# A change to a kernel

A Trainium2 kernel in raw Bass. Each change is traced through the code before it is run; then its result is given, and at the end why.

## The inputs

From the reference program:

~~~python
kernel_name = 'mk_gnn_ffn_d2_gnn_r32_20dd61'
~~~

The reference program's inputs, by name, type and shape:

~~~text
x: float32 [3125, 256]
src: int32 [53125]
dst: int32 [53125]
edge_attr_4: float32 [53125, 4]
edge_attr_8: float32 [53125, 8]
node_vec1: float32 [3125, 1]
L0_gnn_eps: float32 [1]
L0_gnn_W1: float32 [256, 512]
L0_gnn_b1: float32 [512]
L0_gnn_W2: float32 [512, 256]
L0_gnn_b2: float32 [256]
L0_gnn_gamma: float32 [256]
L0_gnn_beta: float32 [256]
L0_ffn_gate_w: float32 [256, 16]
L0_ffn_gate_b: float32 [16]
L0_ffn_w1: float32 [16, 256, 512]
L0_ffn_b1: float32 [16, 512]
L0_ffn_w2: float32 [16, 512, 256]
L0_ffn_b2: float32 [16, 256]
L0_ffn_gamma: float32 [256]
L0_ffn_beta: float32 [256]
L1_gnn_sc_w0: float32 [64, 64]
L1_gnn_sc_w1: float32 [64, 64]
L1_gnn_lin1_w0: float32 [64, 64]
L1_gnn_lin1_w1: float32 [64, 64]
L1_gnn_fc_w1: float32 [8, 64]
L1_gnn_fc_w2: float32 [64, 256]
L1_gnn_lin2_w00: float32 [64, 64]
L1_gnn_lin2_w01: float32 [64, 64]
L1_gnn_lin2_w10: float32 [64, 64]
L1_gnn_lin2_w11: float32 [64, 64]
L1_ffn_W1: float32 [256, 1024]
L1_ffn_b1: float32 [1024]
L1_ffn_Wg: float32 [1024, 8]
L1_ffn_bg: float32 [8]
L1_ffn_Wd: float32 [8, 1024, 256]
L1_ffn_bd: float32 [8, 256]
~~~

## The kernel

This version passes the check below. Parts that the changes do not touch are left out, as marked.

~~~python
from contextlib import ExitStack
import math
import concourse.bass as bass
from concourse import mybir
N, D = 3125, 256
E = 53125
P = 125
T = N // P
G = 5
NG = T // G
W = G * P
CUTS = [(0, 313), (313, W)]
# ... lines 13 to 19 left out
SLOTS = 8
NEB = -(-NEB // SLOTS) * SLOTS
TOK = 128
EPS = 1e-5
# ... lines 24 to 30 left out
F32, BF16, I32, U32 = mybir.dt.float32, mybir.dt.bfloat16, mybir.dt.int32, mybir.dt.uint32
ALU, ACT, AX = mybir.AluOpType, mybir.ActivationFunctionType, mybir.AxisListType
ds = bass.ds
# ... lines 34 to 37 left out
class Phase:
    spent = []
    def __init__(self, nc, name):
        self.nc, self.name, self.ctx, self.taken = nc, name, ExitStack(), []
# ... lines 42 to 51 left out
    def sb(self, name, shape, dt=F32):
        return self.ctx.enter_context(self.nc.sbuf_tensor(f"{self.name}_{name}", shape, dt))
    def ps(self, name, shape, dt=F32):
        return self.ctx.enter_context(self.nc.psum_tensor(f"{self.name}_ps_{name}", shape, dt))
    def sem(self, name):
        self.taken.append(self.nc.alloc_semaphore(f"{self.name}_{name}"))
        return self.taken[-1]
    def sems(self, name, n):
        return [self.sem(f"{name}{j}") for j in range(n)]
def load_inputs(nc, k):
    with Phase(nc, "load") as ph:
        rows = ph.sb("rows", [VEC_ROWS, 128])
        iota_i = ph.sb("iota_i", [128, N], I32)
        ps_cols = ph.ps("cols", [128, 128])
        loaded, zeroed, made = ph.sem("loaded"), ph.sem("zeroed"), ph.sem("made")
        cols_ready, copied = ph.sem("cols_ready"), ph.sem("copied")
# ... lines 68 to 70 left out
        def _(sp):
# ... lines 72 to 76 left out
            def vec(row, a):
                n = a.shape[-1] // 128 if len(a.shape) == 1 else a.shape[0] * a.shape[1] // 128
                src = a.rearrange("(r c) -> r c", c=128) if len(a.shape) == 1 else a.rearrange("e (r c) -> (e r) c", c=128)
                load(rows[row:row + n, :], src)
# ... lines 81 to 86 left out
            load(k.x_sb[0:P, :, :], k.x.rearrange("(t p) d -> p t d", p=P))
            load(k.gate_b[:, :], k.L0_ffn_gate_b.partition_broadcast(128))
            load(k.bg[:, :], k.L1_ffn_bg.partition_broadcast(128))
# ... lines 90 to 96 left out
        def _(pool):
            pool.memset(k.ident[:, :], 0.0).then_inc(zeroed, 1)
# ... lines 99 to 102 left out
            pool.iota(iota_i[:, :], pattern=[[1, N]], base=0, channel_multiplier=0).then_inc(made, 1)
            pool.wait_ge(zeroed, 3)
            pool.affine_select(out=k.ident[:, :], in_=k.ident[:, :], compare_op=ALU.not_equal, fill=1.0, base=0,
                               pattern=[[-1, 128]], channel_multiplier=1).then_inc(made, 1)
            pool.affine_select(out=k.below[:, :], in_=k.below[:, :], compare_op=ALU.is_gt, fill=0.0, base=-OFF,
                               pattern=[[1, VALS]], channel_multiplier=-1).then_inc(made, 1)
            pool.affine_select(out=k.tri[:, :], in_=k.tri[:, :], compare_op=ALU.is_gt, fill=0.0, base=0,
                               pattern=[[1, 128]], channel_multiplier=-1).then_inc(made, 1)
        @block.tensor
        def _(pe):
            pe.wait_ge(loaded, count)
            pe.wait_ge(made, 6)
# ... lines 115 to 120 stand in the diff
            dve.tensor_copy(k.iota[:, :], iota_i[:, :]).then_inc(copied, 1)
            dve.wait_ge(loaded, count)
# ... lines 123 to 128 stand in the diff
        self.std, self.rstd = ph.sb("ln_std", [128, G]), ph.sb("ln_rstd", [128, G])
        self.stats_done, self.mv_done = ph.sem("ln_stats_done"), ph.sem("ln_mv_done")
        self.std_done, self.rstd_done = ph.sem("ln_std_done"), ph.sem("ln_rstd_done")
        self.out_done, self.gate = ph.sem("ln_out_done"), ph.sem("ln_gate")
def ln_vector(dve, ln, i, source, target):
    for j in range(G):
        dve.bn_stats(ln.stats[0:P, j, :], source(j)).then_inc(ln.stats_done, 1)
    dve.wait_ge(ln.stats_done, i * G + G)
    pass_on(dve, ln.gate)
    for j in range(G):
        dve.bn_aggr(ln.mv[0:P, j, :], ln.stats[0:P, j, :]).then_inc(ln.mv_done, 1)
    dve.wait_ge(ln.std_done, i + 1)
    dve.wait_ge(ln.mv_done, i * G + G)
    dve.reciprocal(ln.rstd[0:P, :], ln.std[0:P, :]).then_inc(ln.rstd_done, 1)
    dve.wait_ge(ln.rstd_done, i + 1)
    for j in range(G):
        dve.tensor_scalar(target(j), source(j), ln.mv[0:P, j, 0:1], ln.rstd[0:P, j:j + 1],
                          ALU.subtract, ALU.mult).then_inc(ln.out_done, 1)
def ln_scalar(act, k, ln, i):
    act.wait_ge(ln.mv_done, i * G + G)
# ... lines 149 to 173 stand in the diff
            return held.enter_context(nc.sbuf_tensor(f"edges_{name}", shape, dt))
        e = Kept()
        e.rec = sb("rec", [128, EC, REC])
        e.onehot = sb("onehot", [128, ER, T, EG], BF16)
        e.cum = sb("cum", [128, ER + 1, T * EG], BF16)
        e.base = sb("base", [128, T * EG])
        e.unsorted = sb("unsorted", [128, 1], I32)
        count_edges(nc, k, e)
        place_edges(nc, k, e)
def count_edges(nc, k, e):
    BG = T * EG
    chunks = [(c, min(128, BG - c)) for c in range(0, BG, 128)]
    with Phase(nc, "count") as ph:
# ... lines 187 to 193 left out
        ps_tot = ph.ps("tot", [128, len(chunks)])
        ps_base = ph.ps("base", [128, BG])
        ps_falls = ph.ps("falls", [128, 1])
        dst_in, next_in, other_in = ph.sem("dst_in"), ph.sem("next_in"), ph.sem("other_in")
        step = ph.sem("step")
# ... lines 199 to 210 left out
        def _(act):
# ... lines 212 to 215 left out
            act.activation(e.rec[0:P, :, 0:8], ea8[0:P, :, :], ACT.Copy).then_inc(fields, 1)
            act.activation(e.rec[0:P, :, 8:12], ea4[0:P, :, :], ACT.Copy).then_inc(fields, 1)
# ... lines 218 to 222 left out
        def _(pe):
# ... lines 224 to 226 left out
            for c, (at, n) in enumerate(chunks):
# ... lines 228 to 235 left out
        def _(dve):
            done = [0]
            def chain(ins):
                done[0] += 1
                ins.then_inc(step, 1)
                dve.wait_ge(step, done[0])
# ... lines 242 to 271 left out
def place_edges(nc, k, e):
    BG = T * EG
    with Phase(nc, "place") as ph:
# ... lines 275 to 286 left out
        step, rank_step = ph.sem("step"), ph.sem("rank_step")
        rank_ready, rank_read, staged = ph.sem("rank_ready"), ph.sem("rank_read"), ph.sem("staged")
        scattered = ph.sems("scattered", G)
        tail_made, stored, tail_stored, gate = ph.sem("tail_made"), ph.sem("stored"), ph.sem("tail_stored"), ph.sem("gate")
# ... lines 291 to 328 left out
        def _(dve):
# ... lines 330 to 351 left out
            done = [0]
            def chain(ins):
                done[0] += 1
                ins.then_inc(step, 1)
                dve.wait_ge(step, done[0])
# ... lines 357 to 384 left out
def row(buf, at, lo=0, hi=None, parts=P):
    return buf[0:parts, ds(at, 1), lo:hi].rearrange("p o d -> p (o d)")
def node_ids(k, tile):
    return k.iota[:, ds(tile * P, P)].unsqueeze(1).to_broadcast([128, 2, P])
def sum_neighbours(nc, k):
    with Phase(nc, "sum") as ph:
        rec = [ph.sb(f"rec{s}", [128, 2, REC]) for s in range(SLOTS)]
        got = [[ph.sb(f"got{s}{u}", [128, D]) for u in range(2)] for s in range(SLOTS)]
        onehot = [ph.sb(f"onehot{s}", [128, 2, P]) for s in range(SLOTS)]
# ... lines 394 to 396 left out
        masked, gate = ph.sem("masked"), ph.sem("gate")
# ... lines 398 to 455 left out
def gin_mlp(nc, k):
    HID = 512
    HC = HID // 128
    with Phase(nc, "gin") as ph:
# ... lines 460 to 462 left out
        hid = ph.sb("hid", [128, HC, W])
        h2 = ph.sb("h2", [128, 2, NG, W])
        stats = ph.sb("stats", [128, 2, 2 * NG, 6])
        mv, std, rstd = ph.sb("mv", [128, 2, 2]), ph.sb("std", [128, 2]), ph.sb("rstd", [128, 2])
        scale, shift = ph.sb("scale", [128, 2]), ph.sb("shift", [128, 2])
        bn = ph.sb("bn", [128, 2, W])
        ps_t = [ph.ps(f"t{s}", [128, 2, 128]) for s in range(2)]
        ps_h = [ph.ps(f"h{s}", [128, 512]) for s in range(4)]
        w_in = ph.sem("w_in")
        h_made, turned, kept = ph.sem("h_made"), ph.sem("turned"), ph.sem("kept")
        hid_sum, hid_made, out_sum, out_made = ph.sem("hid_sum"), ph.sem("hid_made"), ph.sem("out_sum"), ph.sem("out_made")
        step, bn_std = ph.sem("step"), ph.sem("bn_std")
        bn_made, bn_turned, x_made, gate = ph.sem("bn_made"), ph.sem("bn_turned"), ph.sem("x_made"), ph.sem("gate")
# ... lines 476 to 481 left out
        def _(dve):
# ... lines 483 to 495 left out
            done = [4 * NG]
            def chain(ins):
                done[0] += 1
                ins.then_inc(step, 1)
                dve.wait_ge(step, done[0])
# ... lines 501 to 520 left out
        def _(act):
            with act.Fori(0, NG) as i:
# ... lines 523 to 527 left out
                for c, (a, b) in enumerate(CUTS):
                    for m in range(HC):
# ... lines 530 to 532 left out
                        act.activation(hid[:, m, a:b], ps_h[(c * HC + m) % 4][:, 0:b - a], ACT.Relu,
                                       bias=k.cols[:, GNN_B1 + m:GNN_B1 + m + 1]).then_inc(hid_made, 1)
# ... lines 535 to 582 left out
class Experts:
    def __init__(self, nc, ctx, name, n, picks, hid, own_w1):
        self.name, self.n, self.picks, self.hid, self.own_w1 = name, n, picks, hid, own_w1
        self.cols = T * picks
        self.blocks = (N * picks + n * (TOK - 1)) // TOK
        self.blocks += -self.blocks % 4
        def sb(what, shape, dt=F32):
            return ctx.enter_context(nc.sbuf_tensor(f"{name}_{what}", shape, dt))
        self.onehot = sb("onehot", [128, n, self.cols], BF16)
        self.prob = sb("prob", [128, self.cols])
        self.slot_i = sb("slot_i", [128, self.cols], I32)
        self.block_expert = sb("block_expert", [128, self.blocks], I32)
        self.rows = nc.dram_tensor(f"{name}_rows", [self.blocks * TOK, D], F32, kind="Internal").ap()
        self.results = nc.dram_tensor(f"{name}_results", [self.blocks * TOK, D], F32, kind="Internal").ap()
def pick_slots(nc, k, m):
# ... lines 598 to 601 left out
    with Phase(nc, f"{m.name}_slots") as ph:
# ... lines 603 to 615 left out
        step, zero_made, zero_stored = ph.sem("step"), ph.sem("zero_made"), ph.sem("zero_stored")
# ... lines 617 to 644 left out
        def _(dve):
            done = [0]
            def chain(ins):
                done[0] += 1
                ins.then_inc(step, 1)
                dve.wait_ge(step, done[0])
# ... lines 651 to 688 left out
        staged, gate = ph.sem("staged"), ph.sem("gate")
# ... lines 690 to 714 left out
def run_experts(nc, k, m, w1_dram, w2_dram, bias_row, function):
    HC = m.hid // 128
    S = 4
    with Phase(nc, f"{m.name}_run") as ph:
# ... lines 719 to 723 left out
        hid = [ph.sb(f"hid{b}", [128, HC, TOK]) for b in range(2)]
        res = [ph.sb(f"res{s}", [128, D]) for s in range(S)]
        HB = HC // 4
        ps_t = [ph.ps(f"t{b}", [128, 2, TOK]) for b in range(2)]
        ps_h = [[ph.ps(f"h{b}{c}", [128, 4, TOK]) for c in range(HB)] for b in range(2)]
        ps_r = [ph.ps(f"r{b}", [128, D]) for b in range(2)]
        w1_in, w2_in, rows_in, stored = (ph.sems(x, S) for x in ("w1_in", "w2_in", "rows_in", "stored"))
        turned, kept, hid_sum, hid_made, res_sum, res_made = (
            ph.sem(x) for x in ("turned", "kept", "hid_sum", "hid_made", "res_sum", "res_made"))
        gate = ph.sem("gate")
# ... lines 734 to 756 left out
        def _(pe):
# ... lines 758 to 761 left out
            def hidden(n, i, s, b, banks_used=True):
                pe.wait_ge(kept, n + 1)
                if m.own_w1:
                    landed(w1_in, i, s)
                if banks_used:
                    pe.wait_ge(hid_made, n - 1)
                for c in range(HC):
                    for q in range(2):
                        last = pe.matmul(ps_h[b][c // 4][:, c % 4, :], w1[s % n_w1][:, q, c * 128:(c + 1) * 128],
                                         rows_t[b][:, q, :], start=(q == 0), stop=(q == 1))
                    if c % 4 == 3:
                        last.then_inc(hid_sum, 1)
            def result(n, i, s, b, bank_used=True):
                landed(w2_in, i, s)
                pe.wait_ge(hid_made, n + 1)
# ... lines 777 to 781 left out
            def turn(i, first=False):
                for s in range(S):
# ... lines 784 to 787 left out
                    if not first or s >= 2:
                        pe.wait_ge(kept, n - 1)
                    for q in range(2):
                        last = pe.transpose(ps_t[b][:, q, :], rows[s][:, q * 128:(q + 1) * 128], k.ident[:, :])
                    last.then_inc(turned, 1)
                    if not first or s >= 2:
                        result(n - 2, i, s - 2, b, bank_used=not first)
# ... lines 795 to 797 left out
            hidden(m.blocks - 1, turns - 1, S - 1, 1)
# ... lines 799 to 801 left out
        def _(act):
            def turn(i, first=False):
                for s in range(S):
                    n, b = i * S + s, s % 2
                    e = act.value_load(m.block_expert[0:1, ds(n, 1)], min_val=0, max_val=m.n - 1) if m.own_w1 else 0
                    if not first or s >= 2:
                        act.wait_ge(res_sum, n - 1)
                    for c in range(HC):
                        if c % 4 == 0:
                            act.wait_ge(hid_sum, n * HB + c // 4 + 1)
                            pass_on(act, gate)
                        last = act.activation(hid[b][:, c, :], ps_h[b][c // 4][:, c % 4, :], function,
                                              bias=k.cols[:, ds(bias_row + c + e * HC, 1)] if m.own_w1 else
                                              k.cols[:, bias_row + c:bias_row + c + 1])
                    last.then_inc(hid_made, 1)
# ... lines 817 to 820 left out
        def _(dve):
            def finish(n, i, s, b, slot_used=True):
                dve.wait_ge(res_sum, n + 1)
                if slot_used:
                    dve.wait_ge(stored[s % S], i * 16 - (16 if s < 0 else 0))
                dve.tensor_copy(res[s % S][:, :], ps_r[b][:, :]).then_inc(res_made, 1)
            def turn(i, first=False, second=False):
                for s in range(S):
                    n, b = i * S + s, s % 2
                    dve.wait_ge(turned, n + 1)
                    dve.tensor_copy(rows_t[b][:, :, :], ps_t[b][:, :, :]).then_inc(kept, 1)
# ... lines 832 to 839 left out
        @block.gpsimd
        def _(pool):
            with pool.Fori(0, turns) as i:
                for s in range(S):
                    n = i * S + s
                    pool.wait_ge(res_made, n + 1)
                    pass_on(pool, gate)
# ... lines 847 to 926 stand in the diff
        ln = LayerNorm(ph)
        bias = ph.sb("bias", [m.n, D])
        idx_st = ph.sb("idx_st", [128, G, K], I32)
        got = ph.sb("got", [128, G, K, D])
        mix, mix_w = ph.sb("mix", [128, G, m.n, K]), ph.sb("mix_w", [128, G, m.n])
        mix_t = ph.sb("mix_t", [m.n, G, P])
        z, zn = ph.sb("z", [128, G, D]), ph.sb("zn", [128, G, D])
        ps_m = [ph.ps(f"m{s}", [128, 128]) for s in range(2)]
        ps_b = [ph.ps(f"b{s}", [128, D]) for s in range(2)]
# ... lines 936 to 939 left out
        bias_sum, z_made, zn_made, stored, gate = (ph.sem(x) for x in ("bias_sum", "z_made", "zn_made", "stored", "gate"))
# ... lines 941 to 943 left out
        def _(sp):
            sp.dma_start(bias[:, :], bias_dram).then_inc(bias_in, 16)
            if not norm:
                sp.wait_ge(zn_made, T)
                sp.dma_start(k.out.rearrange("(t p) d -> p t d", p=P), k.x_sb[0:P, :, :]).then_inc(stored, 16)
                sp.wait_ge(stored, 16)
        @block.gpsimd
        def _(pool):
            with pool.Fori(0, NG) as i:
                for j in range(G):
                    pool.wait_ge(idx_made, i * G + j + 1)
                    pass_on(pool, gate)
                    for q in range(K):
                        pool.indirect_dma_start(got[0:P, j, q, :], None, m.results,
                                                bass.IndirectOffsetOnAxis(ap=idx_st[0:P, j, q:q + 1].bitcast(U32), axis=0))\
                            .then_inc(got_in[j], 16)
        @block.vector
        def _(dve):
            with dve.Fori(0, NG) as i:
                for j in range(G):
                    dve.tensor_copy(idx_st[0:P, j, :], m.slot_i[0:P, ds((i * G + j) * K, K)]).then_inc(idx_made, 1)
                for j in range(G):
                    cols = ds((i * G + j) * K, K)
                    dve.tensor_tensor(mix[0:P, j, :, :], m.onehot[0:P, :, cols],
                                      m.prob[0:P, cols].unsqueeze(1).to_broadcast([P, m.n, K]), ALU.mult).then_inc(mix_made, 1)
                dve.wait_ge(mix_made, i * G + G)
                pass_on(dve, gate)
                for j in range(G):
                    dve.tensor_reduce(mix_w[0:P, j, :], mix[0:P, j, :, :], AX.X, ALU.add).then_inc(mixed, 1)
                for j in range(G):
                    base = row(k.xn_sb if norm else k.x_sb, i * G + j)
                    dve.wait_ge(bias_sum, i * G + j + 1)
                    pass_on(dve, gate)
                    dve.tensor_tensor(z[0:P, j, :], ps_b[j % 2][0:P, :], base, ALU.add).then_inc(z_made, 1)
                    dve.wait_ge(got_in[j], (i + 1) * 16 * K)
                    for q in range(K):
                        dve.wait_ge(z_made, (i * G + j) * ZS + q + 1)
                        ins = dve.scalar_tensor_tensor(z[0:P, j, :] if norm or q < K - 1 else base, got[0:P, j, q, :],
                                                       m.prob[0:P, ds((i * G + j) * K + q, 1)], z[0:P, j, :], ALU.mult, ALU.add)
                        ins.then_inc(z_made, 1)
                if norm:
# ... lines 985 to 987 left out
                    dve.wait_ge(ln.out_done, i * G + G)
# ... lines 989 to 994 left out
                    group = k.x_sb[0:P, ds(i * G, G), :]
                    dve.tensor_tensor(group, zn[0:P, :, :], group, ALU.add).then_inc(zn_made, 1)
            if not norm:
                dve.wait_ge(z_made, T * ZS)
                dve.sem_inc(zn_made, T)
# ... lines 1000 to 1009 left out
        def _(pe):
            pe.wait_ge(bias_in, 16)
            pe.sem_inc(mix_kept, 2)
            def tiles(i, first=False):
                for j in range(G):
                    pe.wait_ge(mixed, i * G + j + 1)
                    pe.wait_ge(mix_kept, i * G + j + 1)
                    pe.transpose(ps_m[j % 2][0:m.n, 0:P], mix_w[0:P, j, :], k.ident[0:P, 0:P]).then_inc(mix_turned, 1)
                for j in range(G):
                    pe.wait_ge(mix_kept, i * G + j + 3)
                    if not first or j >= 2:
                        pe.wait_ge(z_made, (i * G + j - 2) * ZS + 1)
                    pe.matmul(ps_b[j % 2][0:P, :], mix_t[:, j, :], bias[:, :], start=True, stop=True).then_inc(bias_sum, 1)
# ... lines 1023 to 1027 left out
def edge_table(nc, k):
    with Phase(nc, "table") as ph:
        ln = LayerNorm(ph)
        raw = ph.sb("raw", [128, 2, 2, 128])
        w = ph.sb("w", [128, 2, 2, 128])
        xs, xq, x_t = ph.sb("xs", [128, G, D]), ph.sb("xq", [128, G, D]), ph.sb("x_t", [128, G, 2, P])
        y = ph.sb("y", [128, G, D])
        ps_t = [ph.ps(f"t{s}", [128, 2, 128]) for s in range(2)]
# ... lines 1036 to 1038 left out
        apart, turned, kept, made, y_made, added = (ph.sem(x) for x in ("apart", "turned", "kept", "made", "y_made", "added"))
        stored, gate = ph.sem("stored"), ph.sem("gate")
# ... lines 1041 to 1073 left out
        def _(act):
            def tiles(i, first=False):
                ln_scalar(act, k, ln, i)
                for j in range(G):
                    act.wait_ge(ln.out_done, i * G + j + 1)
                    act.activation(xq[0:P, j, 0:MUL], xs[0:P, j, 0:MUL], ACT.Copy).then_inc(apart, 1)
                    act.activation(xq[0:P, j, MUL:D].rearrange("p (c u) -> p c u", c=3), vectors_apart(xs[0:P, j, :]), ACT.Copy)\
                       .then_inc(apart, 1)
                for j in range(G):
                    act.wait_ge(turned, i * G + j + 1)
                    act.activation(x_t[:, j, :, :], ps_t[j % 2][:, :, 0:P], ACT.Copy).then_inc(kept, 1)
                for j in range(G):
                    act.wait_ge(made, i * G + j + 1)
                    if not first:
                        act.wait_ge(stored, i * 16)
                    pass_on(act, gate)
                    act.activation(y[0:P, j, :], ps_y[j % 2][0:P, :], ACT.Copy, scale=k.node_a[0:P, ds(i * G + j, 1)])\
                       .then_inc(y_made, 1)
# ... lines 1092 to 1095 left out
        def _(pe):
            pe.wait_ge(w_made, 2)
            pe.sem_inc(kept, 2)
            def tiles(i, first=False):
                for j in range(G):
                    pe.wait_ge(apart, (i * G + j) * 2 + 2)
                    pe.wait_ge(kept, i * G + j + 1)
                    for q in range(2):
                        last = pe.transpose(ps_t[j % 2][:, q, 0:P], xq[0:P, j, q * 128:(q + 1) * 128], k.ident[0:P, 0:P])
                    last.then_inc(turned, 1)
                for j in range(G):
                    pe.wait_ge(kept, i * G + j + 3)
                    if not first or j >= 2:
                        pe.wait_ge(y_made, i * G + j - 1)
                        pe.wait_ge(added, (i * G + j - 1) * 2)
                    for which, ps in enumerate((ps_y, ps_s)):
                        for q in range(2):
                            last = pe.matmul(ps[j % 2][0:P, q * 128:(q + 1) * 128], x_t[:, j, q, :], w[:, which, q, :],
                                             start=True, stop=True)
                    last.then_inc(made, 1)
# ... lines 1116 to 1118 left out
def sum_messages(nc, k):
    with Phase(nc, "msg") as ph:
# ... lines 1121 to 1123 left out
        onehot = [ph.sb(f"onehot{b}", [128, 2, P]) for b in range(2)]
        onehot_ea0 = [ph.sb(f"onehot_ea0{b}", [128, 2, P]) for b in range(2)]
        attr_t = [ph.sb(f"attr_t{b}", [2 * REC, 128]) for b in range(2)]
        hid = [ph.sb(f"hid{b}", [128, 128]) for b in range(2)]
# ... lines 1128 to 1133 left out
        w_in, w_made = ph.sem("w_in"), ph.sem("w_made")
        rec_in, got_in = ph.sems("rec_in", SLOTS), ph.sems("got_in", SLOTS)
        attr_turned, attr_kept, hid_sum, hid_made, w_sum = (
# ... lines 1137 to 1139 left out
        fc1_zero, cleared, gate = ph.sem("fc1_zero"), ph.sem("cleared"), ph.sem("gate")
# ... lines 1141 to 1252 left out
        def _(dve):
# ... lines 1254 to 1267 left out
            def turn(i, first=False):
                tile_before = None if first else tile_of(i * SLOTS - 1)
                for s in range(SLOTS):
# ... lines 1271 to 1290 left out
                    dve.tensor_tensor(m[:, :, 4, :], w[:, :, 2, :], dot[b][:, :, :], ALU.mult).then_inc(msg_made, 1)
# ... lines 1292 to 1298 left out
def update_nodes(nc, k):
    FACTOR = C_X / math.sqrt(20.0) / math.sqrt(2 * MUL)
    with Phase(nc, "update") as ph:
# ... lines 1302 to 1304 left out
        ps_t = [ph.ps(f"t{s}", [128, 4, 128]) for s in range(2)]
        ps_o = [ph.ps(f"o{s}", [128, D]) for s in range(2)]
        raw_zero, raw_in, w_made, staged, turned, kept, made, added, gate = (
            ph.sem(x) for x in ("raw_zero", "raw_in", "w_made", "staged", "turned", "kept", "made", "added", "gate"))
# ... lines 1309 to 1317 left out
        def _(dve):
            dve.memset(raw[:, :, :], 0.0).then_inc(raw_zero, 1)
            dve.wait_ge(raw_in, 128)
            dve.tensor_scalar(w[:, :, :], raw[:, :, :], FACTOR, None, ALU.mult).then_inc(w_made, 1)
            dve.sem_inc(turned, G)
            with dve.Fori(0, NG) as i:
                for j in range(G):
                    dve.wait_ge(turned, i * G + j + 1)
                    pass_on(dve, gate)
                    dve.tensor_copy(tile[0:P, j, :, :].rearrange("p k v -> p (k v)"), row(k.agg, i * G + j)).then_inc(staged, 1)
                for j in range(G):
                    dve.wait_ge(made, i * G + j + 1)
                    pass_on(dve, gate)
                    x, a = row(k.x_sb, i * G + j), k.node_a[0:P, ds(i * G + j, 1)]
                    dve.scalar_tensor_tensor(x[:, 0:MUL], ps_o[j % 2][0:P, 0:MUL], a, x[:, 0:MUL], ALU.mult, ALU.add).then_inc(added, 1)
                    dve.scalar_tensor_tensor(vectors_apart(x), ps_o[j % 2][0:P, MUL:D].rearrange("p (c u) -> p c u", c=3), a,
                                             vectors_apart(x), ALU.mult, ALU.add).then_inc(added, 1)
        @block.scalar
        def _(act):
            with act.Fori(0, NG) as i:
                for j in range(G):
                    act.wait_ge(turned, i * G + j + 1 + G)
                    act.activation(tile_t[:, j, :, :], ps_t[j % 2][:, :, 0:P], ACT.Copy).then_inc(kept, 1)
        @block.tensor
        def _(pe):
            pe.wait_ge(w_made, 1)
            pe.sem_inc(kept, 2)
            def tiles(i, first=False):
                for j in range(G):
                    pe.wait_ge(staged, i * G + j + 1)
                    pe.wait_ge(kept, i * G + j + 1)
                    for q in range(4):
                        last = pe.transpose(ps_t[j % 2][:, q, 0:P], tile[0:P, j, q, :], k.ident[0:P, 0:P])
                    last.then_inc(turned, 1)
                for j in range(G):
                    pe.wait_ge(kept, i * G + j + 3)
                    if not first or j >= 2:
                        pe.wait_ge(added, (i * G + j - 1) * 2)
                    for h in range(2):
                        for q in (h, h + 2):
                            last = pe.matmul(ps_o[j % 2][0:P, h * 128:(h + 1) * 128], tile_t[:, j, q, :], w[:, q, :],
                                             start=(q == h), stop=(q == h + 2))
                    last.then_inc(made, 1)
            tiles(0, first=True)
            with pe.Fori(1, NG) as i:
                tiles(i)
# ... lines 1364 to 1383 stand in the diff
            sp.dma_start(w1[:, :, :], k.L1_ffn_W1.rearrange("(c p) h -> p c h", p=128)).then_inc(w_in, 16)
# ... lines 1385 to 1441 stand in the diff
                        pe.wait_ge(hid_made, i * H2 + c * HC + h + 1)
                        for q in range(2):
# ... lines 1444 to 1454 stand in the diff
          'L1_gnn_lin1_w0', 'L1_gnn_lin1_w1', 'L1_gnn_fc_w1', 'L1_gnn_fc_w2', 'L1_gnn_lin2_w00', 'L1_gnn_lin2_w01',
          'L1_gnn_lin2_w10', 'L1_gnn_lin2_w11', 'L1_ffn_W1', 'L1_ffn_b1', 'L1_ffn_Wg', 'L1_ffn_bg', 'L1_ffn_Wd',
          'L1_ffn_bd']
def build(nc, inputs, out, stop=99):
    k = Kept()
    (k.x, k.src, k.dst, k.edge_attr_4, k.edge_attr_8, k.node_vec1, k.L0_gnn_eps, k.L0_gnn_W1, k.L0_gnn_b1,
     k.L0_gnn_W2, k.L0_gnn_b2, k.L0_gnn_gamma, k.L0_gnn_beta, k.L0_ffn_gate_w, k.L0_ffn_gate_b, k.L0_ffn_w1,
# ... lines 1462 to 1466 left out
    with ExitStack() as ctx:
        def sb(name, shape, dt=F32):
            return ctx.enter_context(nc.sbuf_tensor(name, shape, dt))
        k.x_sb = sb("x_sb", [128, T, D])
        k.xn_sb = sb("xn_sb", [128, T, D])
        k.ident = sb("ident", [128, 128])
# ... lines 1473 to 1476 left out
        k.iota = sb("iota", [128, N])
        k.cols = sb("cols", [128, VEC_ROWS])
        k.gate_b = sb("gate_b", [128, 16])
        k.bg = sb("bg", [128, 8])
# ... lines 1481 to 1483 left out
        k.eps5 = sb("eps5", [128, 1])
        k.node_a = sb("node_a", [128, T])
# ... lines 1486 to 1489 left out
        k.xn_dram = dram("xn_dram", [N, D])
# ... lines 1491 to 1496 left out
        with nc.sbuf_tensor("agg0", [128, T, D], F32) as k.agg:
# ... lines 1498 to 1538 left out
~~~

## The check

Each version is built for the chip and then run in the instruction-level simulator with its race detector on. The run must end, and the outputs must be finite and agree with the reference within bounds. A version can fail by a data race, a semaphore race, a deadlock, NaN or inf, wrong values, a read of memory that it has not written, or a refusal by the build. The simulator fills memory that was never written with NaN and refuses most reads of bytes that still belong to an earlier tile.

## Change 1, to the kernel above

~~~diff
--- before.py
+++ after.py
@@ -115,6 +115,7 @@
             pe.transpose(ps_cols[:, 0:VEC_ROWS], rows[:, :], k.ident[0:VEC_ROWS, 0:VEC_ROWS]).then_inc(cols_ready, 1)
         @block.vector
         def _(dve):
+            dve.memset(k.eps5[:, :], EPS).then_inc(copied, 1)
             dve.wait_ge(cols_ready, 1)
             dve.tensor_copy(k.cols[:, :], ps_cols[:, 0:VEC_ROWS]).then_inc(copied, 1)
             dve.wait_ge(made, 6)
@@ -123,6 +124,30 @@
             dve.tensor_scalar(k.eps[:, :], k.eps[:, :], 1.0, None, ALU.add).then_inc(copied, 1)
 def pass_on(eng, gate):
     eng.sem_inc(gate, 1)
+class RowNorm:
+    def __init__(self, ph):
+        self.stats, self.mv = ph.sb("ln_stats", [128, T, 6]), ph.sb("ln_mv", [128, T, 2])
+        self.std, self.rstd = ph.sb("ln_std", [128, T]), ph.sb("ln_rstd", [128, T])
+        self.stats_done, self.mv_done = ph.sem("ln_stats_done"), ph.sem("ln_mv_done")
+        self.std_done, self.rstd_done = ph.sem("ln_std_done"), ph.sem("ln_rstd_done")
+        self.out_done = ph.sem("ln_out_done")
+def norm_stats(dve, k, ln):
+    with dve.Fori(0, NG) as i:
+        for j in range(G):
+            dve.bn_stats(row(ln.stats, i * G + j), row(k.x_sb, i * G + j)).then_inc(ln.stats_done, 1)
+    dve.wait_ge(ln.stats_done, T)
+    for t in range(T):
+        dve.bn_aggr(ln.mv[0:P, t, :], ln.stats[0:P, t, :]).then_inc(ln.mv_done, 1)
+    dve.wait_ge(ln.std_done, 1)
+    dve.reciprocal(ln.rstd[0:P, :], ln.std[0:P, :]).then_inc(ln.rstd_done, 1)
+    dve.wait_ge(ln.mv_done, T)
+    dve.wait_ge(ln.rstd_done, 1)
+def norm_root(act, k, ln):
+    act.wait_ge(ln.mv_done, T)
+    act.activation(ln.std[0:P, :], ln.mv[0:P, :, 1], ACT.Sqrt, bias=k.eps5[0:P, 0:1]).then_inc(ln.std_done, 1)
+def norm_tile(dve, k, ln, tile, target):
+    dve.tensor_scalar(target, row(k.x_sb, tile), row(ln.mv, tile, 0, 1), ln.rstd[0:P, ds(tile, 1)],
+                      ALU.subtract, ALU.mult).then_inc(ln.out_done, 1)
 class LayerNorm:
     def __init__(self, ph):
         self.stats, self.mv = ph.sb("ln_stats", [128, G, 6]), ph.sb("ln_mv", [128, G, 2])
@@ -149,25 +174,26 @@
     act.activation(ln.std[0:P, :], ln.mv[0:P, :, 1], ACT.Sqrt, bias=k.eps5[0:P, 0:1]).then_inc(ln.std_done, 1)
 def first_norm(nc, k):
     with Phase(nc, "norm0") as ph:
-        ln = LayerNorm(ph)
-        stored, eps_made = ph.sem("stored"), ph.sem("eps_made")
+        ln = RowNorm(ph)
+        stored, gate = ph.sem("stored"), ph.sem("gate")
         block = ph.ctx.enter_context(nc.Block())
         @block.vector
         def _(dve):
-            dve.memset(k.eps5[:, :], EPS).then_inc(eps_made, 1)
+            norm_stats(dve, k, ln)
             with dve.Fori(0, NG) as i:
-                ln_vector(dve, ln, i, lambda j: k.x_sb[0:P, ds(i * G + j, 1), :].rearrange("p o d -> p (o d)"),
-                          lambda j: k.xn_sb[0:P, ds(i * G + j, 1), :].rearrange("p o d -> p (o d)"))
+                for j in range(G):
+                    norm_tile(dve, k, ln, i * G + j, row(k.xn_sb, i * G + j))
         @block.scalar
         def _(act):
-            act.wait_ge(eps_made, 1)
-            with act.Fori(0, NG) as i:
-                ln_scalar(act, k, ln, i)
+            norm_root(act, k, ln)
         @block.sync
         def _(sp):
-            sp.wait_ge(ln.out_done, T)
-            sp.dma_start(k.xn_dram.rearrange("(t p) d -> p t d", p=P), k.xn_sb[0:P, :, :]).then_inc(stored, 16)
-            sp.wait_ge(stored, 16)
+            with sp.Fori(0, NG) as i:
+                sp.wait_ge(ln.out_done, i * G + G)
+                pass_on(sp, gate)
+                sp.dma_start(k.xn_dram[ds(i * W, W), :].rearrange("(j p) d -> p j d", p=P), k.xn_sb[0:P, ds(i * G, G), :])\
+                  .then_inc(stored, 16)
+            sp.wait_ge(stored, 16 * NG)
 def sort_edges(nc, k):
     with ExitStack() as held:
         def sb(name, shape, dt=F32):
@@ -847,80 +873,114 @@
                     pool.dma_start(m.results[ds(n * TOK, TOK), :], res[s][:, :]).then_inc(stored[s], 16)
             for s in range(S):
                 pool.wait_ge(stored[s], 16 * turns)
+def best_of(dve, chain, logit, best, score, place, onehot, n, iota_down):
+    wide = [P, T, n]
+    chain(dve.tensor_reduce(best, logit, AX.X, ALU.max))
+    chain(dve.tensor_tensor(score, logit, best.unsqueeze(2).to_broadcast(wide), ALU.is_equal))
+    chain(dve.tensor_tensor(score, score, iota_down.unsqueeze(1).to_broadcast(wide), ALU.mult))
+    chain(dve.tensor_reduce(place, score, AX.X, ALU.max))
+    chain(dve.tensor_tensor(onehot, iota_down.unsqueeze(1).to_broadcast(wide), place.unsqueeze(2).to_broadcast(wide), ALU.is_equal))
+def make_iota_down(dve, chain, k, down, n):
+    chain(dve.tensor_scalar(down, k.iota[0:P, 0:n], -1.0, float(n), ALU.mult, ALU.add))
 def route_first(nc, k, m):
     with Phase(nc, "route0") as ph:
-        ln = LayerNorm(ph)
+        ln = RowNorm(ph)
         gw = ph.sb("gw", [128, 2, m.n])
-        xs, x_t = ph.sb("xs", [128, G, D]), ph.sb("x_t", [128, 2, W])
-        logit = ph.sb("logit", [128, G, m.n])
-        top, top_i, top_f = ph.sb("top", [128, G, 8]), ph.sb("top_i", [128, G, 8], U32), ph.sb("top_f", [128, G, 2])
-        diff, ratio, den = ph.sb("diff", [128, G]), ph.sb("ratio", [128, G]), ph.sb("den", [128, G])
-        ps_t = [ph.ps(f"t{s}", [128, 2, 128]) for s in range(2)]
+        xs, x_t = ph.sb("xs", [128, G, D]), ph.sb("x_t", [128, G, 2, P])
+        logit, score = ph.sb("logit", [128, T, m.n]), ph.sb("score", [128, T, m.n])
+        first, rest, down = ph.sb("first", [128, T, m.n]), ph.sb("rest", [128, T, m.n]), ph.sb("down", [128, m.n])
+        best, place = ph.sb("best", [128, 2, T]), ph.sb("place", [128, T])
+        diff, ratio, den = ph.sb("diff", [128, T]), ph.sb("ratio", [128, T]), ph.sb("den", [128, T])
+        ps_t = [ph.ps(f"t{s}", [128, 2, 128]) for s in range(4)]
         ps_l = ph.ps("l", [128, G, m.n])
-        w_in, turned, kept, logit_sum = ph.sem("w_in"), ph.sem("turned"), ph.sem("kept"), ph.sem("logit_sum")
+        w_in, turned, kept, logit_sum, logit_made = (ph.sem(x) for x in ("w_in", "turned", "kept", "logit_sum", "logit_made"))
         spread, step, diff_made, ratio_made = ph.sem("spread"), ph.sem("step"), ph.sem("diff_made"), ph.sem("ratio_made")
         gate = ph.sem("gate")
         block = ph.ctx.enter_context(nc.Block())
-        STEPS = 2 + 2 * G + 5
         @block.sync
         def _(sp):
             sp.dma_start(gw[:, :, :], k.L0_ffn_gate_w.rearrange("(c p) e -> p c e", p=128)).then_inc(w_in, 16)
         @block.vector
         def _(dve):
-            with dve.Fori(0, NG) as i:
-                at = [i * STEPS]
-                def chain(ins):
-                    at[0] = at[0] + 1
-                    ins.then_inc(step, 1)
-                    dve.wait_ge(step, at[0])
-                    pass_on(dve, gate)
-                ln_vector(dve, ln, i, lambda j: row(k.x_sb, i * G + j), lambda j: xs[0:P, j, :])
+            norm_stats(dve, k, ln)
+            def group(i, first_turn=False):
+                for j in range(G):
+                    if not first_turn:
+                        dve.wait_ge(turned, i * G + j - G + 1)
+                        dve.wait_ge(spread, i * G + j - G + 1)
+                    norm_tile(dve, k, ln, i * G + j, xs[0:P, j, :])
+                if not first_turn:
+                    logits(i - 1)
+            def logits(i):
                 dve.wait_ge(logit_sum, i * G + G)
-                chain(dve.tensor_tensor(logit[0:P, :, :], ps_l[0:P, :, :], k.gate_b[0:P, :].unsqueeze(1).to_broadcast([P, G, m.n]),
-                                        ALU.add))
-                for j in range(G):
-                    chain(dve.max(top[0:P, j, :], logit[0:P, j, :]))
-                    chain(dve.max_index(top_i[0:P, j, :], top[0:P, j, :], logit[0:P, j, :]))
-                chain(dve.tensor_copy(top_f[0:P, :, :], top_i[0:P, :, 0:2]))
-                dve.tensor_tensor(diff[0:P, :], top[0:P, :, 1], top[0:P, :, 0], ALU.subtract).then_inc(diff_made, 1)
-                dve.wait_ge(ratio_made, i + 1)
-                chain(dve.tensor_scalar(den[0:P, :], ratio[0:P, :], 1.0, None, ALU.add))
-                chain(dve.reciprocal(den[0:P, :], den[0:P, :]))
-                prob = m.prob[0:P, ds(i * 2 * G, 2 * G)].rearrange("p (j q) -> p j q", q=2)
-                chain(dve.tensor_copy(prob[:, :, 0], den[0:P, :]))
-                chain(dve.tensor_tensor(prob[:, :, 1], den[0:P, :], ratio[0:P, :], ALU.mult))
-                chain(dve.tensor_tensor(m.onehot[0:P, :, ds(i * 2 * G, 2 * G)],
-                                        top_f[0:P, :, :].rearrange("p j q -> p (j q)").unsqueeze(1).to_broadcast([P, m.n, 2 * G]),
-                                        k.iota[0:P, 0:m.n].unsqueeze(2).to_broadcast([P, m.n, 2 * G]), ALU.is_equal))
+                dve.tensor_tensor(logit[0:P, ds(i * G, G), :], ps_l[0:P, :, :],
+                                  k.gate_b[0:P, :].unsqueeze(1).to_broadcast([P, G, m.n]), ALU.add).then_inc(logit_made, 1)
+            group(0, first_turn=True)
+            with dve.Fori(1, NG) as i:
+                group(i)
+            logits(NG - 1)
+            done = [0]
+            def chain(ins):
+                done[0] += 1
+                ins.then_inc(step, 1)
+                dve.wait_ge(step, done[0])
+            dve.wait_ge(logit_made, NG)
+            make_iota_down(dve, chain, k, down[0:P, :], m.n)
+            picks = m.onehot[0:P, :, :].rearrange("p e (t q) -> p q t e", q=2)
+            best_of(dve, chain, logit[0:P, :, :], best[0:P, 0, :], score[0:P, :, :], place[0:P, :], first[0:P, :, :], m.n, down[0:P, :])
+            chain(dve.tensor_copy(picks[:, 0, :, :], first[0:P, :, :]))
+            chain(dve.scalar_tensor_tensor(rest[0:P, :, :], first[0:P, :, :], -3.0e38, logit[0:P, :, :], ALU.mult, ALU.add))
+            best_of(dve, chain, rest[0:P, :, :], best[0:P, 1, :], score[0:P, :, :], place[0:P, :], picks[:, 1, :, :], m.n, down[0:P, :])
+            dve.tensor_tensor(diff[0:P, :], best[0:P, 1, :], best[0:P, 0, :], ALU.subtract).then_inc(diff_made, 1)
+            dve.wait_ge(ratio_made, 1)
+            chain(dve.tensor_scalar(den[0:P, :], ratio[0:P, :], 1.0, None, ALU.add))
+            chain(dve.reciprocal(den[0:P, :], den[0:P, :]))
+            prob = m.prob[0:P, :].rearrange("p (t q) -> p t q", q=2)
+            chain(dve.tensor_copy(prob[:, :, 0], den[0:P, :]))
+            chain(dve.tensor_tensor(prob[:, :, 1], den[0:P, :], ratio[0:P, :], ALU.mult))
         @block.scalar
         def _(act):
-            with act.Fori(0, NG) as i:
-                ln_scalar(act, k, ln, i)
+            norm_root(act, k, ln)
+            def tiles(i, first_turn=False):
                 for j in range(G):
                     act.wait_ge(ln.out_done, i * G + j + 1)
                     pass_on(act, gate)
                     act.activation(row(k.xn_sb, i * G + j), xs[0:P, j, :], ACT.Copy).then_inc(spread, 1)
                     act.wait_ge(turned, i * G + j + 1)
-                    pass_on(act, gate)
-                    act.activation(x_t[:, :, j * P:(j + 1) * P], ps_t[j % 2][:, :, 0:P], ACT.Copy).then_inc(kept, 1)
-                act.wait_ge(diff_made, i + 1)
-                act.activation(ratio[0:P, :], diff[0:P, :], ACT.Exp).then_inc(ratio_made, 1)
+                    if not first_turn:
+                        act.wait_ge(logit_sum, i * G + j - G + 1)
+                    act.activation(x_t[:, j, :, :], ps_t[j % 4][:, :, 0:P], ACT.Copy).then_inc(kept, 1)
+            tiles(0, first_turn=True)
+            with act.Fori(1, NG) as i:
+                tiles(i)
+            act.wait_ge(diff_made, 1)
+            act.activation(ratio[0:P, :], diff[0:P, :], ACT.Exp).then_inc(ratio_made, 1)
         @block.tensor
         def _(pe):
             pe.wait_ge(w_in, 16)
-            pe.sem_inc(kept, 2)
-            with pe.Fori(0, NG) as i:
-                for j in range(G):
-                    pe.wait_ge(ln.out_done, i * G + j + 1)
+            def logits(i, first_turn=False):
+                if not first_turn:
+                    pe.wait_ge(logit_made, i)
+                for j in range(G):
                     pe.wait_ge(kept, i * G + j + 1)
                     for q in range(2):
-                        last = pe.transpose(ps_t[j % 2][:, q, 0:P], xs[0:P, j, q * 128:(q + 1) * 128], k.ident[0:P, 0:P])
+                        last = pe.matmul(ps_l[0:P, j, :], x_t[:, j, q, :], gw[:, q, :], start=(q == 0), stop=(q == 1))
+                    last.then_inc(logit_sum, 1)
+            def transposes(i, first_turn=False):
+                for j in range(G):
+                    pe.wait_ge(ln.out_done, i * G + j + 1)
+                    if j == 4:
+                        pe.wait_ge(kept, i * G + 1)
+                    elif not first_turn:
+                        pe.wait_ge(kept, i * G)
+                    for q in range(2):
+                        last = pe.transpose(ps_t[j % 4][:, q, 0:P], xs[0:P, j, q * 128:(q + 1) * 128], k.ident[0:P, 0:P])
                     last.then_inc(turned, 1)
-                for j in range(G):
-                    pe.wait_ge(kept, i * G + j + 3)
-                    for q in range(2):
-                        last = pe.matmul(ps_l[0:P, j, :], x_t[:, q, j * P:(j + 1) * P], gw[:, q, :], start=(q == 0), stop=(q == 1))
-                    last.then_inc(logit_sum, 1)
+            transposes(0, first_turn=True)
+            logits(0, first_turn=True)
+            with pe.Fori(1, NG) as i:
+                transposes(i)
+                logits(i)
 def combine(nc, k, m, bias_dram, norm):
     K = m.picks
     with Phase(nc, f"{m.name}_combine") as ph:
@@ -1364,20 +1424,19 @@
 def route_second(nc, k, m):
     HC = m.hid // 128
     with Phase(nc, "route1") as ph:
-        ln = LayerNorm(ph)
+        ln = RowNorm(ph)
         w1, wg = ph.sb("w1", [128, 2, m.hid]), ph.sb("wg", [128, HC, m.n])
         xs, x_t, hid = ph.sb("xs", [128, G, D]), ph.sb("x_t", [128, 2, W]), ph.sb("hid", [128, HC, W])
-        logit, top, top_i = ph.sb("logit", [128, G, m.n]), ph.sb("top", [128, G, 8]), ph.sb("top_i", [128, G, 8], U32)
-        top_f, total = ph.sb("top_f", [128, G]), ph.sb("total", [128, G])
-        shifted, expd = ph.sb("shifted", [128, G, m.n]), ph.sb("expd", [128, G, m.n])
+        logit, score, picked = (ph.sb(x, [128, T, m.n]) for x in ("logit", "score", "picked"))
+        shifted, expd, down = ph.sb("shifted", [128, T, m.n]), ph.sb("expd", [128, T, m.n]), ph.sb("down", [128, m.n])
+        best, place, total = ph.sb("best", [128, T]), ph.sb("place", [128, T]), ph.sb("total", [128, T])
         ps_t = [ph.ps(f"t{s}", [128, 2, 128]) for s in range(2)]
         ps_h = [ph.ps(f"h{s}", [128, 512]) for s in range(4)]
         ps_l = ph.ps("l", [128, G, m.n])
-        w_in, turned, kept, hid_sum, hid_made, logit_sum = (
-            ph.sem(x) for x in ("w_in", "turned", "kept", "hid_sum", "hid_made", "logit_sum"))
+        w_in, turned, kept, hid_sum, hid_made, logit_sum, logit_made = (
+            ph.sem(x) for x in ("w_in", "turned", "kept", "hid_sum", "hid_made", "logit_sum", "logit_made"))
         spread, step, shift_made, exp_made, gate = (ph.sem(x) for x in ("spread", "step", "shift_made", "exp_made", "gate"))
         block = ph.ctx.enter_context(nc.Block())
-        STEPS = 1 + 2 * G + 4
         H2 = 2 * HC
         @block.sync
         def _(sp):
@@ -1385,57 +1444,77 @@
             sp.dma_start(wg[:, :, :], k.L1_ffn_Wg.rearrange("(c p) h -> p c h", p=128)).then_inc(w_in, 16)
         @block.vector
         def _(dve):
-            with dve.Fori(0, NG) as i:
-                at = [i * STEPS]
-                def chain(ins):
-                    at[0] = at[0] + 1
-                    ins.then_inc(step, 1)
-                    dve.wait_ge(step, at[0])
-                    pass_on(dve, gate)
-                ln_vector(dve, ln, i, lambda j: row(k.x_sb, i * G + j), lambda j: xs[0:P, j, :])
-                dve.wait_ge(logit_sum, i * G + G)
-                chain(dve.tensor_tensor(logit[0:P, :, :], ps_l[0:P, :, :], k.bg[0:P, :].unsqueeze(1).to_broadcast([P, G, m.n]), ALU.add))
-                for j in range(G):
-                    chain(dve.max(top[0:P, j, :], logit[0:P, j, :]))
-                    chain(dve.max_index(top_i[0:P, j, :], top[0:P, j, :], logit[0:P, j, :]))
-                chain(dve.tensor_copy(top_f[0:P, :], top_i[0:P, :, 0]))
-                dve.tensor_tensor(shifted[0:P, :, :], logit[0:P, :, :], top[0:P, :, 0:1].to_broadcast([P, G, m.n]), ALU.subtract)\
-                   .then_inc(shift_made, 1)
-                dve.wait_ge(exp_made, i + 1)
-                chain(dve.tensor_reduce(total[0:P, :], expd[0:P, :, :], AX.X, ALU.add))
-                chain(dve.reciprocal(m.prob[0:P, ds(i * G, G)], total[0:P, :]))
-                chain(dve.tensor_tensor(m.onehot[0:P, :, ds(i * G, G)], top_f[0:P, :].unsqueeze(1).to_broadcast([P, m.n, G]),
-                                        k.iota[0:P, 0:m.n].unsqueeze(2).to_broadcast([P, m.n, G]), ALU.is_equal))
+            norm_stats(dve, k, ln)
+            def logits(i):
+                dve.wait_ge(logit_sum, i + 1)
+                dve.tensor_tensor(logit[0:P, ds(i * G, G), :], ps_l[0:P, :, :], k.bg[0:P, :].unsqueeze(1).to_broadcast([P, G, m.n]),
+                                  ALU.add).then_inc(logit_made, 1)
+            def group(i, first_turn=False):
+                for j in range(G):
+                    if not first_turn:
+                        dve.wait_ge(turned, i * G + j - G + 1)
+                        dve.wait_ge(spread, i * G + j - G + 1)
+                    norm_tile(dve, k, ln, i * G + j, xs[0:P, j, :])
+                if not first_turn:
+                    logits(i - 1)
+            group(0, first_turn=True)
+            with dve.Fori(1, NG) as i:
+                group(i)
+            logits(NG - 1)
+            done = [0]
+            def chain(ins):
+                done[0] += 1
+                ins.then_inc(step, 1)
+                dve.wait_ge(step, done[0])
+            dve.wait_ge(logit_made, NG)
+            make_iota_down(dve, chain, k, down[0:P, :], m.n)
+            best_of(dve, chain, logit[0:P, :, :], best[0:P, :], score[0:P, :, :], place[0:P, :], picked[0:P, :, :], m.n, down[0:P, :])
+            dve.tensor_tensor(shifted[0:P, :, :], logit[0:P, :, :], best[0:P, :].unsqueeze(2).to_broadcast([P, T, m.n]), ALU.subtract)\
+               .then_inc(shift_made, 1)
+            chain(dve.tensor_copy(m.onehot[0:P, :, :].rearrange("p e t -> p t e"), picked[0:P, :, :]))
+            dve.wait_ge(exp_made, 1)
+            chain(dve.tensor_reduce(total[0:P, :], expd[0:P, :, :], AX.X, ALU.add))
+            chain(dve.reciprocal(m.prob[0:P, :], total[0:P, :]))
         @block.scalar
         def _(act):
-            with act.Fori(0, NG) as i:
-                ln_scalar(act, k, ln, i)
+            norm_root(act, k, ln)
+            def group(i, first_turn=False):
                 for j in range(G):
                     act.wait_ge(ln.out_done, i * G + j + 1)
                     pass_on(act, gate)
                     act.activation(row(k.xn_sb, i * G + j), xs[0:P, j, :], ACT.Copy).then_inc(spread, 1)
                     act.wait_ge(turned, i * G + j + 1)
-                    pass_on(act, gate)
                     act.activation(x_t[:, :, j * P:(j + 1) * P], ps_t[j % 2][:, :, 0:P], ACT.Copy).then_inc(kept, 1)
                 for c, (a, b) in enumerate(CUTS):
                     for h in range(HC):
                         act.wait_ge(hid_sum, i * H2 + c * HC + h + 1)
                         act.activation(hid[:, h, a:b], ps_h[h % 4][:, 0:b - a], ACT.Gelu,
                                        bias=k.cols[:, FFN1_B1 + h:FFN1_B1 + h + 1]).then_inc(hid_made, 1)
-                act.wait_ge(shift_made, i + 1)
-                act.activation(expd[0:P, :, :], shifted[0:P, :, :], ACT.Exp).then_inc(exp_made, 1)
+            with act.Fori(0, NG) as i:
+                group(i)
+            act.wait_ge(shift_made, 1)
+            act.activation(expd[0:P, :, :], shifted[0:P, :, :], ACT.Exp).then_inc(exp_made, 1)
         @block.tensor
         def _(pe):
             pe.wait_ge(w_in, 32)
             pe.sem_inc(kept, 2)
             pe.sem_inc(hid_made, 4)
-            with pe.Fori(0, NG) as i:
+            def logits(i, bank_used=True):
+                pe.wait_ge(hid_made, i * H2 + H2 + 4)
+                if bank_used:
+                    pe.wait_ge(logit_made, i)
+                for j in range(G):
+                    for h in range(HC):
+                        last = pe.matmul(ps_l[0:P, j, :], hid[:, h, j * P:(j + 1) * P], wg[:, h, :], start=(h == 0), stop=(h == HC - 1))
+                last.then_inc(logit_sum, 1)
+            def transposes(i):
                 for j in range(G):
                     pe.wait_ge(ln.out_done, i * G + j + 1)
                     pe.wait_ge(kept, i * G + j + 1)
                     for q in range(2):
                         last = pe.transpose(ps_t[j % 2][:, q, 0:P], xs[0:P, j, q * 128:(q + 1) * 128], k.ident[0:P, 0:P])
                     last.then_inc(turned, 1)
+            def hidden(i):
                 pe.wait_ge(kept, i * G + G + 2)
                 for c, (a, b) in enumerate(CUTS):
                     for h in range(HC):
@@ -1444,11 +1523,16 @@
                             last = pe.matmul(ps_h[h % 4][:, 0:b - a], w1[:, q, h * 128:(h + 1) * 128], x_t[:, q, a:b],
                                              start=(q == 0), stop=(q == 1))
                         last.then_inc(hid_sum, 1)
-                pe.wait_ge(hid_made, i * H2 + H2 + 4)
-                for j in range(G):
-                    for h in range(HC):
-                        last = pe.matmul(ps_l[0:P, j, :], hid[:, h, j * P:(j + 1) * P], wg[:, h, :], start=(h == 0), stop=(h == HC - 1))
-                    last.then_inc(logit_sum, 1)
+            transposes(0)
+            hidden(0)
+            transposes(1)
+            logits(0, bank_used=False)
+            hidden(1)
+            with pe.Fori(2, NG) as i:
+                transposes(i)
+                logits(i - 1)
+                hidden(i)
+            logits(NG - 1)
 _NAMES = ['x', 'src', 'dst', 'edge_attr_4', 'edge_attr_8', 'node_vec1', 'L0_gnn_eps', 'L0_gnn_W1', 'L0_gnn_b1',
           'L0_gnn_W2', 'L0_gnn_b2', 'L0_gnn_gamma', 'L0_gnn_beta', 'L0_ffn_gate_w', 'L0_ffn_gate_b', 'L0_ffn_w1',
           'L0_ffn_b1', 'L0_ffn_w2', 'L0_ffn_b2', 'L0_ffn_gamma', 'L0_ffn_beta', 'L1_gnn_sc_w0', 'L1_gnn_sc_w1',
~~~

### Trace

1. The diff, hunk by hunk.
   - `load_inputs`: a vector memset of `k.eps5` that increments `copied`.
   - New `RowNorm`, `norm_stats`, `norm_root`, `norm_tile`: buffers of T=25 rows, semaphores `stats_done`, `mv_done`, `std_done`, `rstd_done`, `out_done`.
   - `first_norm`: statistics up front, then five DMAs of `k.xn_sb` on `stored`.
   - `best_of` and `make_iota_down`: max and one-hot by comparison.
   - `route_first`: four `ps_t`, `x_t` as [128,G,2,P], pipelined logits with `logit_made`, selection once over T.
   - `route_second`: likewise pipelined logits with `logit_made` and selection once over T, PE order changed, `logit_sum` once per group.

2. `k.eps5`. The old ACT waited on `eps_made`, which is removed. Who orders the write now? The memset sits in the load block, and the first reader is `norm_root` in a later phase. `k.cols` and `k.iota` are handed over by the same block end. Does the extra `copied` increment shift a wait? The whole vector body is printed, and none of its lines waits on `copied`; the tensor body that follows the loads does not either. It closes, with lines 42 to 51 (phase exit) left out.

3. `norm_stats`. The loop writes stats rows 0 to 24, one increment each. `wait_ge(stats_done, T)` at 25 precedes the 25 `bn_aggr`. ACT waits `mv_done` 25, reads `mv[0:P,:,1]` as [125,25], writes `std`. The reciprocal waits `std_done` 1; afterwards `mv_done` 25 and `rstd_done` 1 are both waited for. The Trainium skill on the Vector engine warns that a [P,1] scalar used right after its producer is read stale without a semaphore. Those two waits cover `mv` and `rstd` for every `norm_tile`. Shapes: `row(ln.stats, t)` is [125,6], `row(ln.mv, t, 0, 1)` is [125,1].

4. `first_norm` DMA. i=0 waits `out_done` 5, i=2 waits 15, i=4 waits 25. Rows i*625 to i*625+624 match tiles 5i to 5i+4 as (j p). Several DMAs share `stored`; could a partial count pass? The only wait is 80, the full sum of 5 × 16, so every increment must have arrived.

5. `route_first`, `xs` slots. Readers of slot j are PE (`turned`) and ACT (`spread`). At i=1, j=0 DVE waits for 1 of each; at i=2, j=3 for 9; at i=4, j=4 for 20. Tile 15+4=19 is the 20th, so both readers of the previous occupant are finished.

6. `route_first`, `ps_t`. Tile j goes to buffer j%4. Tile 4 in group 0 waits `kept` 1, so buffer 0 is free. At i=1, j=0..3 wait `kept` 5 (all earlier copies); j=4 waits 6, meaning tile 5 has been copied out of buffer 0. At i=4: 20, and 21 for j=4. The `sem_inc(kept, 2)` preset is gone, and these counts do not assume it. Each buffer is 1 KiB; might two share a bank while PE writes one and ACT reads the other? The old pair already overlapped this way (tile n written while n-1 is copied) and passed, so a build that packed them would have collided before. Padded, five banks are used of eight.

7. `route_first`, `x_t` and `ps_l`. ACT at i=1, j=0 waits `logit_sum` 1, at i=4, j=4 waits 20: the matmuls that read slot j are finished. PE `logits(i)` waits `kept` i*5+j+1 for each slot, and `logit_made` i before writing `ps_l`. DVE reads `ps_l` after `logit_sum` i*5+5. Each `start` clears the bank's bits, but group j-1 in that bank is already complete, and nothing accumulates across them.

8. Could that pipeline lock? PE: T0, L0, T1, L1. T1 needs `kept` 5 (ACT group 0, which needs only T0) and `out_done` 6, for which DVE needs `turned` 1 and `spread` 1. ACT group 1 needs `logit_sum` from L0, issued before T1. L1 needs `logit_made` 1: DVE finishes the five tiles of group 1, whose waits reach `turned` 5 from T0, then takes `logit_sum` 5. DVE group 2 needs `turned` up to 10 from T1. The last call, `logits(4)`, waits 25 of 25. No cycle.

9. `best_of`. `down` is n-e, 16 down to 1, always positive, so the max over matching entries selects the lowest index on ties and `place` is never 0. Does the masking overflow? first × -3.0e38 + logit stays inside fp32 range; unselected entries keep their logit. `score` and `place` are reused, but each op is chained: `step` is waited before the next. `picks` maps column t*2+q, the layout the old `(j q)` code wrote. Its slices are [125,25,16] with strides 2 and 50 in bf16 SBUF; 0 and 1 are exact. All columns of `m.onehot` and `m.prob` on partitions 0:P are written, the same coverage as before. `logit` is complete by `wait_ge(logit_made, NG)` at 5. `ratio` crosses engines on `diff_made` and `ratio_made`, each reaching 1.

10. `route_second`, PE order: T0, H0, T1, L0, H1, then T(i), L(i-1), H(i), finally L4. Could ACT overwrite `x_t` of group 1 before H0 has read it? ACT waits `turned` 6, produced by T1 after H0; the Trainium skill on the tensor engine says matmuls complete in program order. Could ACT's Gelu for group i overwrite `hid` before L(i-1) reads it? It waits on `hid_sum` of H(i), which follows L(i-1) on PE. Both close.

11. `route_second`, counts. `logit_sum` now rises once per group: DVE waits i+1, 1 to 5. L(i) waits `hid_made` i*H2+H2+4 with the preset 4, thus all of group i. L1 waits `logit_made` 1, L4 waits 4. `ps_t` keeps preset 2: tile 5 waits 6, four real copies, so tile 3 has left buffer 1 and tile 5 also uses buffer 0 in its group (j=0), last held by tile 4 (j=4).

12. Step 11's last clause needs care. With `ps_t[j % 2]`, tile 4 and tile 5 share buffer 0 because G is odd. The wait of 6 guarantees only tiles 0 to 3 copied. Does something else cover tile 4? Previously H0 stood before T1 on PE and waited `kept` 7, five real copies. H0 still stands there: `wait_ge(kept, i*G+G+2)` in `hidden(0)`. In the loop H(i-1) ends the previous trip, before T(i): at i=2, H1 waits 12, ten real copies. The parity hazard is closed each time.

13. `route_second`, locks. T1 needs `out_done` 6 to 10 from DVE group 1, needing only T0 and ACT spreads. ACT reaches group 1 after H0's sums. L0 needs the sixteen Gelus of group 0, with HC=8. DVE takes `logits(0)` after group 1 tiles, then group 2 needs T1. T2 follows H1. No cycle. The tail: `shifted` reads `best` after its chain; `expd` is read after `exp_made` 1; `m.prob` covers 25 columns. Growth in SBUF is a few KiB against larger neighbouring phases.

14. Weighing. No fault found. The riskiest access is PE's transpose of tile 5 into `ps_t[0]` in `route_second` after the reordering, closed by `pe.wait_ge(kept, i * G + G + 2)` in `hidden`. Remaining doubt lies in builder limits and left-out lines. A pass is forecast.

Verdict before the run: it passes the check (chance of passing: 86 in 100).

### Result

The version passed the check.

## Why change 1 passed

A near version failed with a data race:

~~~text
PsumBankConflict: PSUM bank conflict (core 0): PE WRITE(route0_ps_l0) and the earlier DVE READ(route0_ps_l0) both use PSUM bank 4, partitions 0-31, and nothing orders them: the earlier instruction is DVE instruction #797 and engine PE is only synchronized with DVE instructions through #796.
Prior Instruction I-2775 : DVE TensorTensor out=[dt.float32@route0_logit_set:R[DVE_tmp_2780][[400, 125], [1, 16]]] in=[dt.float32@route0_ps_l0_set:[[16, 125], [1, 16]], dt.float32@gate_b_set:[[16, 125], [1, 16]]] op=AluOpType.add  update:S[route0_logit_made]++1
[cut]
~~~

From that version to this one:

~~~diff
--- before.py
+++ after.py
@@ -893,5 +893,5 @@
         diff, ratio, den = ph.sb("diff", [128, T]), ph.sb("ratio", [128, T]), ph.sb("den", [128, T])
         ps_t = [ph.ps(f"t{s}", [128, 2, 128]) for s in range(4)]
-        ps_l = [ph.ps(f"l{s}", [128, m.n]) for s in range(2)]
+        ps_l = ph.ps("l", [128, G, m.n])
         w_in, turned, kept, logit_sum, logit_made = (ph.sem(x) for x in ("w_in", "turned", "kept", "logit_sum", "logit_made"))
         spread, step, diff_made, ratio_made = ph.sem("spread"), ph.sem("step"), ph.sem("diff_made"), ph.sem("ratio_made")
@@ -913,7 +913,7 @@
                     logits(i - 1)
             def logits(i):
-                for j in range(G):
-                    dve.wait_ge(logit_sum, i * G + j + 1)
-                    dve.tensor_tensor(row(logit, i * G + j), ps_l[j % 2][0:P, :], k.gate_b[0:P, :], ALU.add).then_inc(logit_made, 1)
+                dve.wait_ge(logit_sum, i * G + G)
+                dve.tensor_tensor(logit[0:P, ds(i * G, G), :], ps_l[0:P, :, :],
+                                  k.gate_b[0:P, :].unsqueeze(1).to_broadcast([P, G, m.n]), ALU.add).then_inc(logit_made, 1)
             group(0, first_turn=True)
             with dve.Fori(1, NG) as i:
@@ -925,5 +925,5 @@
                 ins.then_inc(step, 1)
                 dve.wait_ge(step, done[0])
-            dve.wait_ge(logit_made, T)
+            dve.wait_ge(logit_made, NG)
             make_iota_down(dve, chain, k, down[0:P, :], m.n)
             picks = m.onehot[0:P, :, :].rearrange("p e (t q) -> p q t e", q=2)
@@ -960,10 +960,10 @@
             pe.wait_ge(w_in, 16)
             def logits(i, first_turn=False):
+                if not first_turn:
+                    pe.wait_ge(logit_made, i)
                 for j in range(G):
                     pe.wait_ge(kept, i * G + j + 1)
-                    if not first_turn or j >= 2:
-                        pe.wait_ge(logit_made, i * G + j - 1)
                     for q in range(2):
-                        last = pe.matmul(ps_l[j % 2][0:P, :], x_t[:, j, q, :], gw[:, q, :], start=(q == 0), stop=(q == 1))
+                        last = pe.matmul(ps_l[0:P, j, :], x_t[:, j, q, :], gw[:, q, :], start=(q == 0), stop=(q == 1))
                     last.then_inc(logit_sum, 1)
             def transposes(i, first_turn=False):
~~~

The easiest place to break is the reuse of `ps_l` in `route_first`. PE must not write the logits bank of group i while DVE still reads group i-1. `pe.wait_ge(logit_made, i)` stands before the whole group, and DVE makes one increment per group. Group 1 therefore waits for 1 and group 4 for 4. In the other direction, DVE reads only after `logit_sum` reaches `i * G + G`.

The near version alternated `ps_l[j % 2]` and waited for `i * G + j - 1` on a count per tile. That is correct for a period of two within a group. But G is 5, so tile 4 (j=4) and tile 5 (i=1, j=0) both use `route0_ps_l0`. Tile 5 waited for 1 * 5 + 0 - 1 = 4, which covers the reads of tiles 0 to 3; the read of tile 4 needs 5.

The message says the same: PE writes `route0_ps_l0`, the earlier DVE read is #797, and PE is synchronized only through #796, one instruction short. That #797 belongs to tile 4 is likely, since the message names no tile.

The deciding rule is in the message and in the Trainium skill's PSUM page: a TensorE write and a VectorE read of one bank and quadrant must be ordered.

On a chip. No chip run of this version is shown, and a pass in the simulator leaves that open.

The trace in hindsight. The forecast was right. Step 7 decided it: `logit_made` i is waited for before PE writes `ps_l`, and DVE reads after `i*5+5`. Recounted, these are 1 to 4 for groups 1 to 4, and 5 to 25. Step 8 is incomplete: its "T1 needs `kept` 5" leaves out j=4, which waits for 6, as step 6 states; tile 5's copy needs only `turned` 6 and `logit_sum` 1, so no cycle forms. Step 14 named `ps_t[0]` of `route_second` as riskiest; its parity argument in step 12 (7 - 2 = 5 real copies) holds, but the near fault was the same parity in `ps_l`. Step 2 leaned on the left-out phase exit and step 13 estimated space without a sum; the result settles both for the build and simulator only.

To carry over. When buffers indexed by `j % 2` are reused across groups of an odd size G, recount the wait at j=0 of the next group: its previous user is the last tile of the group before, one tile back and not two.
